# A change to a kernel

A Trainium2 kernel in Tile for eight cores. Each change is traced through the code before it is run; then its result is given, and at the end why.

## The inputs

From the reference program:

~~~python
kernel_name = 'mk_audio_tower_d2_tok_audfeat4096_r4_3700bc'
~~~

The reference program's inputs, by name, type and shape, before any split over the cores:

~~~text
x: bfloat16 [16, 64, 2048]
L0_tok_conv_in_w: bfloat16 [128, 64, 7]
L0_tok_dw_w: bfloat16 [128, 1, 5]
L0_tok_dw_b: bfloat16 [128]
L0_tok_pw_w: bfloat16 [128, 128, 1]
L0_tok_gn1_w: bfloat16 [128]
L0_tok_gn1_b: bfloat16 [128]
L0_tok_gn2_w: bfloat16 [128]
L0_tok_gn2_b: bfloat16 [128]
L0_attn_Wq: bfloat16 [4096, 1024]
L0_attn_Wk: bfloat16 [1024, 1024]
L0_attn_Wv: bfloat16 [1024, 1024]
L0_attn_Wo: bfloat16 [1024, 4096]
L0_ffn_route_w: bfloat16 [8, 1024]
L0_ffn_A: bfloat16 [8, 16, 1024]
L0_ffn_Bw: bfloat16 [8, 1024, 16]
L1_ffn_W: bfloat16 [1024, 1024]
L1_ffn_b: bfloat16 [1024]
L1_ffn_Wq: bfloat16 [256, 1024]
L1_ffn_Wk: bfloat16 [256, 1024]
L1_ffn_A: bfloat16 [8, 16, 1024]
L1_ffn_Bm: bfloat16 [8, 1024, 16]
~~~

## The kernel

This version passes the check below.

~~~python
import contextlib
import itertools
import ml_dtypes
import numpy as np
import concourse.bass as bass
import concourse.tile as tile
from concourse import mybir
from concourse.libnrt import PhysicalAddress, get_dma_mask_from_physical, logical_to_physical_core_id
F32 = mybir.dt.float32
BF = mybir.dt.bfloat16
I32 = mybir.dt.int32
U32 = mybir.dt.uint32
ALU = mybir.AluOpType
ACT = mybir.ActivationFunctionType
AX = mybir.AxisListType
GROUPS = [list(range(8))]
ALL = ("core_a", "core_b", "hbm")
EPS = 1e-5
RSQRT_MAGIC = 520030195.48
RSQRT_C0 = (0.5 * 0.5 ** (1.0 / 3.0)) ** (1.0 / 3.0)
D = 1024
def input_shard_spec():
    return {
        "x": (ALL, None, None),
        "L0_attn_Wq": (ALL, None),
        "L0_attn_Wk": (ALL, None),
        "L0_attn_Wv": (ALL, None),
        "L0_attn_Wo": (None, ALL),
        "L0_ffn_A": (ALL, None, None),
        "L0_ffn_Bw": (None, ALL, None),
        "L1_ffn_W": (ALL, None),
        "L1_ffn_Wq": (ALL, None),
        "L1_ffn_Wk": (ALL, None),
        "L1_ffn_A": (ALL, None, None),
        "L1_ffn_Bm": (None, ALL, None),
    }
def _consts():
    bf = ml_dtypes.bfloat16
    t = np.arange(128, dtype=np.float64)
    inv = 1.0 / 500000.0 ** (np.arange(0, 128, 2, dtype=np.float64) / 128)
    ang = np.concatenate([inv, inv])[:, None] * t[None, :]
    cos, sin = np.cos(ang) * 128.0 ** -0.25, np.sin(ang) * 128.0 ** -0.25
    sgn = np.where(np.arange(128) < 64, 1.0, -1.0)[:, None]
    sq = np.concatenate([np.eye(128), cos, sin * sgn], axis=1)
    n = np.arange(512)
    even, odd = np.arange(0, 512, 2), np.arange(1, 512, 2)
    cols = []
    for f in (even, odd):
        th = 2 * np.pi * ((n[:, None] * f[None, :]) % D) / D
        fc, fs = np.cos(th), np.sin(th)
        if f[0] == 0:
            fc[:, 0] = (-1.0) ** n
        cols += [fc, fs]
    fwd = np.concatenate(cols, axis=1).reshape(4, 128, D).transpose(1, 0, 2).reshape(128, 4 * D)
    lag = np.arange(1, 513)
    f = np.concatenate([even, odd])
    inv_c = np.cos(2 * np.pi * ((f[:, None] * lag[None, :]) % D) / D) * (2.0 / D)
    inv_c[0] = (-1.0) ** lag / D
    inv_c = inv_c.reshape(4, 128, 512).transpose(1, 0, 2).reshape(128, 2048)
    return sq.astype(bf), fwd.astype(bf), inv_c.astype(bf)
def kernel(tc, ins, outs):
    nc = tc.nc
    out = outs[0]
    sq_np, fwd_np, inv_np = _consts()
    sq_d = nc.inline_tensor(sq_np, name="c_sq")
    fwd_d = nc.inline_tensor(fwd_np, name="c_fwd")
    inv_d = nc.inline_tensor(inv_np, name="c_inv")
    zd = [nc.dram_tensor(f"zd{b}", [128 * 2048, 1], BF) for b in range(2)]
    with (
        tc.sbuf_pool(name="const", bufs=1) as cp,
        tc.sbuf_pool(name="big", bufs=1) as big,
        tc.sbuf_pool(name="src", bufs=1) as sp,
        tc.sbuf_pool(name="keep", bufs=1) as kp,
        tc.sbuf_pool(name="small", bufs=4) as sm,
        tc.psum_pool(name="ps", bufs=6) as pm,
        tc.psum_pool(name="pt", bufs=2) as pt,
    ):
        def psum():
            return pm.tile([128, 512], F32, name="m", tag="m")
        def psum_t():
            return pt.tile([128, 1024], BF, name="t", tag="t")
        def rsqrt_steps(z, v, neg_var=False):
            ve = sm.tile([128, 1], F32, name="ve")
            t = sm.tile([128, 1], F32, name="tt")
            if neg_var:
                nc.vector.tensor_scalar(ve[:], v, 0.0, EPS, ALU.min, ALU.subtract)
            else:
                nc.vector.tensor_scalar(ve[:], v, -1.0, EPS, ALU.mult, ALU.subtract)
            yield
            nc.vector.tensor_scalar(z[:].bitcast(I32), ve[:].bitcast(I32), -0.5, RSQRT_MAGIC, ALU.mult, ALU.add)
            yield
            c = RSQRT_C0
            for _ in range(2):
                nc.vector.scalar_tensor_tensor(t[:], z[:], ve[:], z[:], ALU.mult, ALU.mult)
                yield
                nc.vector.scalar_tensor_tensor(z[:], t[:], 3.0 * c * c, z[:], ALU.add, ALU.mult)
                yield
                c = 2.0 * c ** 3
        def rsqrt(v, neg_var=False):
            z = sm.tile([128, 1], F32, name="z")
            run(rsqrt_steps(z, v, neg_var))
            return z
        def run(*gens):
            live = list(gens)
            while live:
                live = [g for g in live if next(g, live) is not live]
        def transpose8(xn, dst3, both=False):
            for half in range(2):
                p = psum_t()
                for k in range(4):
                    c = half * 512 + k * 128
                    nc.tensor.transpose(p[:, k * 128:(k + 1) * 128], xn[:, c:c + 128], ident)
                copy = nc.scalar.copy if half and not both else nc.vector.tensor_copy
                copy(dst3[:, half * 4:half * 4 + 4, :], p[:, 0:512].rearrange("p (k t) -> p k t", k=4))
        x2t = kp.tile([128, 2, 2056], BF, name="x2t", tag="x2")
        nc.vector.memset(x2t[:, :, 0:4], 0.0)
        nc.vector.memset(x2t[:, :, 2048:2056], 0.0)
        warm = cp.tile([1, 2], F32, name="warm")
        nc.vector.memset(warm[:], 0.0)
        wz = kp.tile([128, 512], BF, name="wz", tag="pe", bufs=3)
        nc.gpsimd.memset(wz[:], 0.0)
        csq = cp.tile([128, 384], BF, name="csq")
        nc.sync.dma_start(csq[:, 0:128], sq_d[:, 0:128])
        wc = kp.tile([128, 64, 7], BF, name="wc", tag="qb", bufs=2)
        nc.scalar.dma_start(wc[:], ins["L0_tok_conv_in_w"][:, :, :])
        nc.sync.dma_start(x2t[0:64, 0, 3:2051], ins["x"][0, :, :])
        nc.scalar.dma_start(x2t[64:128, 0, 2:2050], ins["x"][0, :, :])
        pw = kp.tile([128, 128], BF, name="pw")
        nc.scalar.dma_start(pw[:], ins["L0_tok_pw_w"][:, :, 0])
        kvraw = kp.tile([128, 2, 1024], BF, name="kvraw", tag="v")
        nc.sync.dma_start(kvraw[:, 0, :], ins["L0_attn_Wk"][:, :])
        nc.scalar.dma_start(kvraw[:, 1, :], ins["L0_attn_Wv"][:, :])
        nc.sync.dma_start(x2t[0:64, 1, 3:2051], ins["x"][1, :, :])
        nc.scalar.dma_start(x2t[64:128, 1, 2:2050], ins["x"][1, :, :])
        nc.sync.dma_start(csq[:, 128:384], sq_d[:, 128:384])
        ident = csq[:, 0:128]
        cosT = csq[:, 128:256]
        sinS = csq[:, 256:384]
        dww = cp.tile([128, 5], BF, name="dww")
        nc.gpsimd.dma_start(dww[:], ins["L0_tok_dw_w"][:, 0, :])
        prm = cp.tile([128, 5], BF, name="prm")
        for i, nm in enumerate(["dw_b", "gn1_w", "gn1_b", "gn2_w", "gn2_b"]):
            nc.gpsimd.dma_start(prm[:, i:i + 1], ins[f"L0_tok_{nm}"][:].rearrange("(p o) -> p o", o=1))
        oT0 = sp.tile([128, 8192 // 2], BF, name="oT0", tag="oT0")
        qraw = oT0[:].rearrange("p (a f) -> p a f", a=4)
        for i in range(2):
            nc.sync.dma_start(qraw[:, 2 * i:2 * i + 2, :], ins["L0_attn_Wq"][i * 256:(i + 1) * 256, :].rearrange("(a p) f -> p a f", p=128))
        bw_raw = kp.tile([128, 2, 8, 16], BF, name="bw_raw")
        for i, nm in enumerate(["L0_ffn_Bw", "L1_ffn_Bm"]):
            nc.scalar.dma_start(bw_raw[:, i, :, :], ins[nm].rearrange("e o r -> o e r"))
        wraw = kp.tile([128, 1024], BF, name="wraw", tag="xn", bufs=2)
        nc.sync.dma_start(wraw[:], ins["L1_ffn_W"][:, :])
        fraw = kp.tile([128, 1024], BF, name="fraw", tag="xn", bufs=2)
        nc.gpsimd.dma_start(fraw[0:32, :], ins["L1_ffn_Wq"][:, :])
        nc.gpsimd.dma_start(fraw[32:64, :], ins["L1_ffn_Wk"][:, :])
        nc.gpsimd.dma_start(fraw[64:80, :], ins["L1_ffn_A"][0, :, :])
        nc.gpsimd.dma_start(fraw[80:96, :], ins["L0_ffn_A"][0, :, :])
        rw_raw = kp.tile([64, 128], BF, name="rw_raw")
        nc.scalar.dma_start(rw_raw[:], ins["L0_ffn_route_w"].rearrange("e (k p) -> (e k) p", p=128))
        prf = cp.tile([128, 5], F32, name="prf")
        ones = cp.tile([128, 128], F32, name="ones")
        nc.vector.memset(ones[:], 1.0 / 128.0)
        iota8 = cp.tile([128, 8], F32, name="iota8")
        nc.gpsimd.iota(iota8[:], pattern=[[1, 8]], base=0, channel_multiplier=0, allow_small_or_imprecise_dtypes=True)
        rowoff = cp.tile([128, 2], F32, name="rowoff")
        nc.gpsimd.iota(rowoff[:], pattern=[[1022, 2]], base=1, channel_multiplier=2048, allow_small_or_imprecise_dtypes=True)
        nc.gpsimd.tensor_copy(prf[:], prm[:])
        mA = big.tile([128, 10, 8, 128], BF, name="mA", tag="O0")
        oraw = mA[:, 6:10].rearrange("p a k o -> p (a k o)").rearrange("p (c d) -> p c d", c=8)
        mKV = mA[:, 0:2]
        mQ = mA[:, 2:6]
        mO = sp.tile([128, 4, 1024], BF, name="mO", tag="mO")
        mL = sp.tile([128, 2048], BF, name="mL", tag="mL")
        def wtrans(dst, raw, evac=None):
            p = psum_t()
            for k in range(8):
                nc.tensor.transpose(p[:, k * 128:(k + 1) * 128], raw(k), ident)
            done = lambda evac: evac(dst, p[:].rearrange("p (k o) -> p k o", k=8))
            return done(evac) if evac else done
        def sends(items):
            with tc.collective(replica_groups=GROUPS, shared_outs=[d for d, _ in items], sems=len(items)) as cc:
                incs = [
                    cc.remote_dma_broadcast_einops(d, s, remote_sem=sem, repeat="R p f -> S p R f")
                    for (d, s), sem in zip(items, cc.sems)
                ]
                for (d, _), sem, inc in zip(items, cc.sems, incs):
                    cc.wait_inc(sem, inc, acquire=[d])
        eKV = big.tile([128, 8, 2048], BF, name="eKV", tag="KV")
        eQ = [big.tile([128, 8, 2048], BF, name=f"eQ{i}", tag=f"Q{i}") for i in range(2)]
        eO = [None, None]
        def group_affine(mv, gamma, beta, s, bb, bias=None, idle=0):
            if bias is not None:
                nc.vector.tensor_tensor(mv[:, 0:1], mv[:, 0:1], bias, ALU.add)
                yield
            nc.vector.scalar_tensor_tensor(mv[:, 1:2], mv[:, 0:1], mv[:, 0:1], mv[:, 1:2], ALU.mult, ALU.add)
            p = psum_t()[:].bitcast(F32)
            for _ in range(idle):
                nc.tensor.matmul(p[:, 256:512], wz[:, 0:128], wz[:, 0:256], start=True, stop=True)
            nc.tensor.matmul(p[:, 0:2], ones[:], mv[:], start=True, stop=True)
            yield
            tot = sm.tile([128, 2], F32, name="tot")
            nc.vector.tensor_copy(tot[:], p[:, 0:2])
            yield
            var = sm.tile([128, 1], F32, name="var")
            nc.vector.scalar_tensor_tensor(var[:], tot[:, 0:1], tot[:, 0:1], tot[:, 1:2], ALU.mult, ALU.subtract)
            shift = sm.tile([128, 1], F32, name="shift")
            if bias is not None:
                nc.vector.tensor_tensor(shift[:], bias, tot[:, 0:1], ALU.subtract)
            else:
                nc.vector.tensor_scalar(shift[:], tot[:, 0:1], -1.0, None, ALU.mult)
            yield
            r = sm.tile([128, 1], F32, name="z")
            steps = rsqrt_steps(r, var[:], neg_var=True)
            next(steps)
            nc.vector.tensor_tensor(shift[:], shift[:], gamma, ALU.mult)
            yield
            yield from steps
            nc.vector.tensor_tensor(s[:], r[:], gamma, ALU.mult)
            nc.vector.scalar_tensor_tensor(bb[:], shift[:], r[:], beta, ALU.mult, ALU.add)
        h = [None, None]
        m0 = cp.tile([128, 2], F32, name="m0")
        one = cp.tile([128, 128], BF, name="one")
        nc.gpsimd.memset(one[:], 1.0)
        def conv1_mm(b, c, p):
            for m in range(4):
                nc.tensor.matmul(p[:], wcT[:, m, :], x2t[:, b, c * 512 + 2 * m:c * 512 + 2 * m + 512], start=(m == 0), stop=(m == 3))
        def affine_tiles():
            return sm.tile([128, 1], F32, name="gs"), sm.tile([128, 1], F32, name="gb")
        def conv1_gn(mv, s, bb):
            return group_affine(mv, prf[:, 1:2], prf[:, 2:3], s, bb)
        def conv1_pad(b):
            g = kp.tile([128, 2, 1028], BF, name=f"g{b}", tag=f"g{b}")
            nc.vector.memset(g[:, :, 0:1], 0.0)
            nc.vector.memset(g[:, :, 1025:1028], 0.0)
            return g
        def conv1_act(g, pc, s, bb, cs):
            for c in cs:
                nc.scalar.activation(
                    g[:, :, 256 * c + 1:256 * c + 257], pc[c][:].rearrange("p (t r) -> p r t", r=2),
                    ACT.Gelu, bias=bb[:], scale=s[:])
        def conv2_mm(g, c, p):
            for k in range(5):
                o = c * 512 + k // 2
                nc.tensor.matmul(p[:], w2[:, k, :], g[:, k % 2, o:o + 512], start=(k == 0), stop=(k == 4))
        def warmup(n):
            p = psum_t()[:].bitcast(F32)
            for _ in range(n):
                nc.tensor.matmul(p[:], wz[:, 0:128], wz[:], start=True, stop=True)
        def bn(st, i, p):
            nc.vector.bn_stats(st[:, i, :], p[:])
        def bn_sum(st, n):
            mv = sm.tile([128, 2], F32, name="mv")
            nc.vector.bn_aggr(mv[:], st[:, 0:n, :].rearrange("p a b -> p (a b)"))
            return mv
        def conv2_gn(mv, s, bb, idle=0):
            return group_affine(mv, prf[:, 3:4], prf[:, 4:5], s, bb, cbias[:], idle)
        def conv2_act(b, pc, s, bb):
            h[b] = kp.tile([128, 1024], F32, name=f"h{b}", tag=f"h{b}")
            for c in range(2):
                nc.scalar.activation(h[b][:, c * 512:(c + 1) * 512], pc[c][:], ACT.Gelu, bias=bb[:], scale=s[:])
        def norm(b, xn):
            sn = sm.tile([128, 2, 6], F32, name="sn")
            for c in range(2):
                nc.vector.bn_stats(sn[:, c, :], h[b][:, c * 512:(c + 1) * 512])
                yield
            mv = bn_sum(sn, 2)
            nc.gpsimd.tensor_copy(m0[:, b:b + 1], mv[:, 0:1])
            yield
            r = sm.tile([128, 1], F32, name="z")
            yield from rsqrt_steps(r, mv[:, 1:2])
            for c in range(2):
                cols = slice(c * 512, (c + 1) * 512)
                nc.vector.tensor_scalar(xn[:, cols], h[b][:, cols], mv[:, 0:1], r[:], ALU.subtract, ALU.mult)
        def qtrans(a, evac):
            wtrans(mQ[:, a], lambda k: qraw[:, a, k * 128:(k + 1) * 128], evac)
        def otrans(i, evac):
            wtrans(mO[:, i, :].rearrange("p (k o) -> p k o", k=8), lambda k: oraw[:, k, i * 128:(i + 1) * 128], evac)
        dve, act = nc.vector.tensor_copy, nc.scalar.copy
        PE_ORDER = {mybir.EngineType.PE}
        ORDERED = {mybir.EngineType.PE, mybir.EngineType.Activation, mybir.EngineType.DVE}
        kvv = eKV[:].rearrange("p r (a k d) -> p r a k d", a=2, k=8)
        lo, hi = slice(0, 64), slice(64, 128)
        turn = itertools.count()
        def rotate(dst, xb, add):
            k = next(turn) % 2
            xc, sw = tmp[:, 2 * k], tmp[:, 2 * k + 1]
            nc.vector.tensor_tensor(xc, xb, cosT.unsqueeze(1).to_broadcast([128, 4, 128]), ALU.mult)
            for src, to in ((lo, hi), (hi, lo)):
                nc.vector.tensor_tensor(sw[to], xb[src], sinS[src].unsqueeze(1).to_broadcast([64, 4, 128]), ALU.mult)
            add(dst, xc, sw, ALU.add)
        def rope_q(p):
            qb = kp.tile([128, 4, 128], BF, name="qb", tag="qb", bufs=2)
            nc.scalar.copy(qb[:], p[:].rearrange("p (a t) -> p a t", a=4))
            qr = kp.tile([128, 4, 128], BF, name="qr", tag="qr", bufs=6)
            return qr, lambda: rotate(qr[:], qb[:], nc.gpsimd.tensor_tensor)
        def kproj_mm(p, b, j, heads):
            for i in heads:
                for k in range(8):
                    nc.tensor.matmul(p[:, i * 128:(i + 1) * 128], kvv[:, 4 * j + i, 0, k, :], xnT[:, k, b * 128:(b + 1) * 128], start=(k == 0), stop=(k == 7))
        def kproj_out(p):
            kb = kp.tile([128, 4, 128], BF, name="kb", tag="qb", bufs=2)
            nc.scalar.copy(kb[:], p[:].rearrange("p (a t) -> p a t", a=4))
            return kb
        def kproj(b, j):
            p = psum()
            kproj_mm(p, b, j, range(4))
            return kproj_out(p)
        def krope(b, j, kb):
            rotate(kr[:, 4 * j:4 * j + 4, b * 128:(b + 1) * 128], kb[:], nc.vector.tensor_tensor)
        def vproj(b, j):
            p = psum()
            for k in range(8):
                nc.tensor.matmul(p[:].rearrange("p (r d) -> p r d", r=4), xnT[:, k, b * 128:(b + 1) * 128], kvv[:, 4 * j:4 * j + 4, 1, k, :], start=(k == 0), stop=(k == 7))
            nc.scalar.copy(v[:, b, 4 * j:4 * j + 4, :], p[:].rearrange("p (r d) -> p r d", r=4))
        def qproj(n, gp):
            i, gq = divmod(n, 2)
            qv = eQ[i // 2][:].rearrange("p r (a k d) -> p r a k d", a=2, k=8)
            p = psum()
            for j in range(2):
                for k in range(8):
                    nc.tensor.matmul(p[:, j * 256:(j + 1) * 256], qv[:, 4 * gq + 2 * gp + j, i % 2, k, :], xnT[:, k, :], start=(k == 0), stop=(k == 7))
            return p
        def scores(n, b, parts):
            gq = n % 2
            ps = psum()
            for j in range(4):
                sl = slice(2 * (j % 2) + b, 2 * (j % 2) + b + 1)
                nc.tensor.matmul(ps[:, j * 128:(j + 1) * 128], parts[j // 2][:, sl, :].rearrange("p a t -> p (a t)"), kr[:, 4 * gq + j, b * 128:(b + 1) * 128], start=True, stop=True)
            nm = sm.tile([128, 4], F32, name="nm")
            nc.vector.tensor_reduce(nm[:], ps[:].rearrange("p (j t) -> p j t", j=4), axis=AX.X, op=ALU.max, negate=True)
            return ps, nm
        def exps(ps, nm):
            pe = kp.tile([128, 4, 128], BF, name="pe", tag="pe", bufs=3)
            su = sm.tile([128, 4], F32, name="su")
            for j in range(4):
                nc.scalar.activation(pe[:, j, :], ps[:, j * 128:(j + 1) * 128], ACT.Exp, bias=nm[:, j:j + 1], accum_out=su[:, j:j + 1])
            return pe, su
        def normalize(b, pe, su):
            nc.vector.reciprocal(su[:], su[:])
            if not b:
                for j in range(4):
                    nc.vector.tensor_scalar(pe[:, j, :], pe[:, j, :], su[:, j:j + 1], None, ALU.mult)
            else:
                nc.gpsimd.tensor_tensor(pe[:], pe[:], su[:].unsqueeze(2).to_broadcast([128, 4, 128]), ALU.mult)
        def ptrans(pe):
            pp = psum_t()
            for j in range(4):
                nc.tensor.transpose(pp[:, j * 128:(j + 1) * 128], pe[:, j, :], ident)
            peT = kp.tile([128, 4, 128], BF, name="peT", bufs=2)
            nc.vector.tensor_copy(peT[:], pp[:, 0:512].rearrange("p (j t) -> p j t", j=4))
            return peT
        def av(n, b, peT, pv=None):
            i, gq = divmod(n, 2)
            pv = pv or psum()
            for j in range(4):
                nc.tensor.matmul(pv[:, j * 128:(j + 1) * 128], v[:, b, 4 * gq + j, :], peT[:, j, :], start=True, stop=True)
            nc.scalar.copy(oT[b][:, i, 4 * gq:4 * gq + 4, :], pv[:].rearrange("p (j t) -> p j t", j=4))
        def omm(p, b, c, heads, blocks=range(4), whole=True):
            for j in blocks:
                if heads[0] == (0, 0):
                    d = 512 * c + 128 * j
                    nc.tensor.matmul(p[:, j * 128:(j + 1) * 128], h0c[b][:, d:d + 128], ident, start=(j == 0 or not whole), stop=False, skip_group_check=whole)
            for i, g in heads:
                ov = eO[i // 2][:].rearrange("p r (a d) -> p r a d", a=2)
                for j in blocks:
                    d = 512 * c + 128 * j
                    nc.tensor.matmul(p[:, j * 128:(j + 1) * 128], ov[:, g, i % 2, d:d + 128], oT[b][:, i, g, :], start=False, stop=(i == 3 and g == 7), skip_group_check=whole)
        def xt_tile(b):
            x2 = kp.tile([128, 2, 8, 128], BF, name=f"xt{b}", tag=f"g{b}")
            return x2[:, 0], x2[:, 1].rearrange("p (a k) t -> p a (k t)", a=2)
        def absorb(b, k):
            xt, ab, pz, pr, ss = state[b]
            nc.tensor.matmul(pr[:, 128:137], xt[:, k, :], rT[:, :, k], start=(k == 0), stop=(k == 7), skip_group_check=True)
            nc.tensor.matmul(pz[k // 4][:, k % 4 * 128:(k % 4 + 1) * 128], xt[:, k, :], ident, start=(k % 4 == 0), stop=False, skip_group_check=True)
            nc.tensor.matmul(pr[:, 0:128].rearrange("p (r e) -> p r e", r=8), xt[:, k, :], lx[:, :, k, 80:96], start=False, stop=(k == 7), skip_group_check=True)
            for i, (lo_, hi_) in enumerate(((0, 512), (0, 384), (384, 512))):
                if k == (3, 6, 7)[i]:
                    nc.scalar.activation(junk[b][:, lo_:hi_], pz[i > 0][:, lo_:hi_], ACT.Square, accum_out=ss[:, i:i + 1])
            if k > 3:
                for i, op in enumerate((ALU.add, ALU.subtract)):
                    nc.gpsimd.tensor_tensor(ab[:, i, (k - 4) * 128:(k - 3) * 128], xt[:, k - 4, :], xt[:, k, :], op)
        def open_state(b):
            xt, ab = xt_tile(b) if b else xt0
            state[b] = xt, ab, [psum() for _ in range(2)], psum(), sm.tile([128, 3], F32, name="ss3")
        def oproj(b):
            open_state(b)
            xt = state[b][0]
            todo = [divmod(k, 8) for k in range(32)]
            for k in range(8):
                if k % 4 == 0:
                    p = psum()
                for q in range(2):
                    omm(p, b, k // 4, todo[16 * q:16 * q + 16], [k % 4], whole=False)
                    if q == 0 and k:
                        absorb(b, k - 1)
                    if q == 0:
                        yield 1.2, 0.0
                evac = nc.scalar.copy if k % 2 == 0 else nc.vector.tensor_copy
                evac(xt[:, k, :], p[:, k % 4 * 128:(k % 4 + 1) * 128])
                yield 1.1, 0.0
        with tc.manual_schedule(engines=ORDERED):
            nc.scalar.activation(warm[:, 1:2], warm[:, 0:1], ACT.Gelu)
            pwarm = psum()
            for _ in range(5):
                nc.tensor.matmul(pwarm[:], wz[:, 0:128], wz[:], start=True, stop=True)
            wcp = kp.tile([128, 4, 2, 64], BF, name="wcp", tag="pe", bufs=3)
            nc.vector.memset(wcp[:, 3, 1, :], 0.0)
            wcv = wc[:].rearrange("p c k -> p k c")
            nc.vector.tensor_copy(wcp[:, 0:3, :, :], wcv[:, 0:6, :].rearrange("p (m k) c -> p m k c", k=2))
            nc.vector.tensor_copy(wcp[:, 3, 0, :], wcv[:, 6, :])
            wcT = kp.tile([128, 4, 128], BF, name="wcT", tag="pe", bufs=3)
            pwt = psum_t()
            for m in range(4):
                nc.tensor.transpose(pwt[:, m * 128:(m + 1) * 128], wcp[:, m, :, :].rearrange("p k c -> p (k c)"), ident)
            nc.vector.tensor_copy(wcT[:], pwt[:, 0:512].rearrange("p (m o) -> p m o", m=4))
            st = [[sm.tile([128, 4, 6], F32, name="st") for _ in range(2)] for _ in range(2)]
            p0 = [psum() for _ in range(4)]
            p1 = [psum() for _ in range(2)]
            for c in range(4):
                conv1_mm(0, c, p0[c])
                bn(st[0][0], c, p0[c])
            wtrans(mKV[:, 0], lambda k: kvraw[:, 0, k * 128:(k + 1) * 128], act)
            s0 = affine_tiles()
            gn = conv1_gn(bn_sum(st[0][0], 4), *s0)
            next(gn)
            wtrans(mKV[:, 1], lambda k: kvraw[:, 1, k * 128:(k + 1) * 128], act)
            pwt = psum_t()
            nc.tensor.transpose(pwt[:, 0:128], pw[:], ident)
            pwT = kp.tile([128, 128], BF, name="pwT")
            act(pwT[:], pwt[:, 0:128])
            w2 = kp.tile([128, 5, 128], BF, name="w2")
            for k in range(5):
                nc.gpsimd.tensor_scalar(w2[:, k, :], pwT[:], dww[:, k:k + 1], 1.0, ALU.mult, ALU.mult)
            for c in range(2):
                conv1_mm(1, c, p1[c])
            run(gn)
            g0, g1 = conv1_pad(0), conv1_pad(1)
            conv1_act(g0, p0, *s0, range(4))
            pcb = psum_t()[:].bitcast(F32)
            nc.tensor.matmul(pcb[:, 0:1], pwT[:], prm[:, 0:1], start=True, stop=True)
            cbias = cp.tile([128, 1], F32, name="cbias")
            act(cbias[:], pcb[:, 0:1])
            qtrans(0, act)
            for c in range(2):
                bn(st[1][0], c, p1[c])
            nc.vector.memset(oraw[:, :, 0:1], 0.0)
            for j in range(2):
                nc.sync.dma_start(oraw[:, 4 * j:4 * j + 4, :], ins["L0_attn_Wo"][j * 512:(j + 1) * 512, :].rearrange("(c p) d -> p c d", p=128))
            q0 = [psum() for _ in range(2)]
            p1 += [psum() for _ in range(2)]
            for c in range(2):
                conv2_mm(g0, c, q0[c])
                bn(st[0][1], c, q0[c])
            qtrans(1, act)
            t0 = affine_tiles()
            gn = conv2_gn(bn_sum(st[0][1], 2), *t0, idle=4)
            next(gn)
            next(gn)
            for c in (2, 3):
                conv1_mm(1, c, p1[c])
            run(gn)
            for c in (2, 3):
                bn(st[1][0], c, p1[c])
            conv2_act(0, q0, *t0)
            qtrans(2, act)
            sends([(eKV[:], mKV.rearrange("p a k d -> p (a k d)")), (eQ[0][:], mQ[:, 0:2].rearrange("p a k d -> p (a k d)"))])
            warmup(4)
            s1 = affine_tiles()
            gn = conv1_gn(bn_sum(st[1][0], 4), *s1)
            wtrans(mL[:, 0:1024].rearrange("p (k o) -> p k o", k=8), lambda k: wraw[:, k * 128:(k + 1) * 128], act)
            xn0 = kp.tile([128, 1024], BF, name="xn", tag="xn", bufs=2)
            nrm = norm(0, xn0)
            next(gn)
            next(nrm)
            warmup(9)
            run(nrm, gn)
            conv1_act(g1, p1, *s1, (0,))
            xnT = kp.tile([128, 8, 256], BF, name="xnT", tag="xnT")
            transpose8(xn0[:], xnT[:, :, 0:128], both=True)
            conv1_act(g1, p1, *s1, (1, 2, 3))
            kr = kp.tile([128, 8, 256], BF, name="kr", tag="g0")
            tmp = kp.tile([128, 4, 4, 128], BF, name="tmp", tag="g1")
            v = kp.tile([128, 2, 8, 128], BF, name="v", tag="v")
            pk = psum()
            kproj_mm(pk, 0, 0, (0, 1))
            q1 = [psum() for _ in range(2)]
            for c in range(2):
                conv2_mm(g1, c, q1[c])
                bn(st[1][1], c, q1[c])
            kproj_mm(pk, 0, 0, (2, 3))
            kk = kproj_out(pk)
            t1 = affine_tiles()
            gn = conv2_gn(bn_sum(st[1][1], 2), *t1)
            qtrans(3, act)
            sends([(eQ[1][:], mQ[:, 2:4].rearrange("p a k d -> p (a k d)"))])
            next(gn)
            next(gn)
            kk2 = kproj(0, 1)
            run(gn)
            pwt = psum_t()
            for k in range(8):
                nc.tensor.transpose(pwt[:, k * 96:(k + 1) * 96], fraw[0:96, k * 128:(k + 1) * 128], ident[0:96, 0:96])
            conv2_act(1, q1, *t1)
            act(mL[:, 1024:1792], pwt[:, 0:768])
            vproj(0, 0)
            otrans(0, act)
            otrans(1, act)
            vproj(0, 1)
            xn1 = kp.tile([128, 1024], BF, name="xn", tag="xn", bufs=2)
            run(norm(1, xn1))
            transpose8(xn1[:], xnT[:, :, 128:256], both=True)
            nc.scalar.activation(warm[:, 1:2], warm[:, 0:1], ACT.Exp)
            krope(0, 0, kk)
            krope(0, 1, kk2)
        with tc.manual_schedule(engines=PE_ORDER):
            k10 = kproj(1, 0)
            k11 = kproj(1, 1)
            krope(1, 0, k10)
            otrans(2, act)
            otrans(3, act)
            krope(1, 1, k11)
            h0c = [kp.tile([128, 1024], BF, name="h0c", tag="xn", bufs=2) for _ in range(2)]
            for b in range(2):
                nc.gpsimd.tensor_scalar(h0c[b][:], h[b][:], m0[:, b:b + 1], None, ALU.subtract)
            eO[0] = big.tile([128, 8, 2048], BF, name="eO0", tag="O0")
            sends([(eO[0][:], mO[:, 0:2].rearrange("p a d -> p (a d)"))])
            parts = {n: [None, None] for n in range(8)}
            for gp in range(2):
                parts[0][gp], turn_q = rope_q(qproj(0, gp))
                turn_q()
            pwt = psum_t()
            for i in range(2):
                nc.tensor.transpose(pwt[:, i * 128:(i + 1) * 128], bw_raw[:, i, :, :].rearrange("p e r -> p (e r)"), ident)
            nc.tensor.transpose(pwt[:, 256:320], rw_raw[:], ident[0:64, 0:64])
            act(mL[:, 1792:2048], pwt[:, 0:256])
            rT = cp.tile([128, 9, 8], BF, name="rT")
            nc.gpsimd.memset(rT[:, 8, :], -1.0 / D)
            act(rT[:, 0:8, :], pwt[:, 256:320].rearrange("p (e k) -> p e k", e=8))
            for j in range(2):
                vproj(1, j)
            eO[1] = big.tile([128, 8, 2048], BF, name="eO1", tag="KV")
            sends([(eO[1][:], mO[:, 2:4].rearrange("p a d -> p (a d)"))])
            for gp in range(2):
                parts[1][gp], turn_q = rope_q(qproj(1, gp))
                if not gp:
                    turn_q()
            oT1 = kp.tile([128, 4, 8, 128], BF, name="oT1", tag="x2")
            oTa = sp.tile([128, 4, 8, 128], BF, name="oTa", tag="oT0")
            oT = [oTa, oT1]
            state = [None, None]
        with tc.manual_schedule(engines=ORDERED):
            peT = None
            po = [None, None]
            for n in range(8):
                raw = [scores(n, b, parts[n]) for b in range(2)]
                pes = [exps(*r) for r in raw]
                if turn_q:
                    turn_q()
                turn_q = turn_q0 = None
                if n < 6:
                    p = qproj(n + 2, 0)
                    parts[n + 2][0], turn_q0 = rope_q(p)
                    p = qproj(n + 2, 1)
                else:
                    c = n - 6
                    po[c] = psum()
                    todo = [(i, g) for i in range(2) for g in range(8)]
                    omm(po[c], 0, c, todo[:12])
                for b in range(2):
                    normalize(b, *pes[b])
                if turn_q0:
                    turn_q0()
                peT_ = []
                for b in range(2):
                    if peT:
                        av(n - 1, b, peT[b], psum_t()[:].bitcast(F32) if n > 5 else None)
                    if n < 6 and not b:
                        parts[n + 2][1], turn_q = rope_q(p)
                    peT_.append(ptrans(pes[b][0]))
                    if n > 5 and not b:
                        omm(po[c], 0, c, todo[12:])
                peT = peT_
                if n == 1:
                    eL = big.tile([128, 8, 2048], BF, name="eL", tag="Q0")
                    sends([(eL[:], mL[:])])
            omm(po[0], 0, 0, [(2, g) for g in range(8)])
            for b in range(2):
                av(7, b, peT[b], psum_t()[:].bitcast(F32))
            omm(po[1], 0, 1, [(2, g) for g in range(8)])
            xt0 = xt_tile(0)
            for c in range(2):
                omm(po[c], 0, c, [(3, g) for g in range(8)])
                dve(xt0[0][:, 4 * c:4 * c + 4, :], po[c][:].rearrange("p (k t) -> p k t", k=4))
        tbl = big.tile([128, 16, 1024], BF, name="tbl", tag="Q1")
        brow = kp.tile([128, 1024], BF, name="brow", tag="xnT")
        nc.sync.dma_start(brow[:], ins["L1_ffn_b"][:].rearrange("(o d) -> o d", o=1).to_broadcast([128, 1024]))
        nc.sync.dma_start(tbl[:, 0:4, :], fwd_d[:, :].rearrange("p (k f) -> p k f", k=4))
        nc.sync.dma_start(tbl[:, 4:6, :], inv_d[:, :].rearrange("p (k f) -> p k f", k=2))
        itab = tbl[:, 4:6, :].rearrange("p a (j f) -> p (a j) f", j=2)
        lbf = tbl[:, 6, :].rearrange("p (a f) -> p a f", a=2)
        pats0 = tbl[:, 7:10, :]
        zrow = [tbl[:, 12 + b, :] for b in range(2)]
        junk = [tbl[:, 14 + b, :] for b in range(2)]
        lw = eL[:, :, 0:1024].rearrange("p r (k o) -> p r k o", k=8)
        lx = eL[:, :, 1024:1792].rearrange("p r (k o) -> p r k o", k=8)
        lb0 = eL[:, :, 1792:1920]
        lb1 = eL[:, :, 1920:2048]
        def square_sum(b, x, bias=0.0):
            ss = sm.tile([128, 1], F32, name="ss")
            nc.scalar.activation(junk[b], x, ACT.Square, bias=bias, accum_out=ss[:])
            return ss
        def inv_var(ss, scale=1.0):
            r2 = sm.tile([128, 1], F32, name="r2")
            nc.vector.tensor_scalar(r2[:], ss[:], 1.0 / (D * scale), EPS / scale, ALU.mult, ALU.add)
            nc.vector.reciprocal(r2[:], r2[:])
            return r2
        def inv_std(ss):
            ve = sm.tile([128, 1], F32, name="var")
            nc.vector.tensor_scalar(ve[:], ss[:], -1.0 / D, None, ALU.mult)
            return rsqrt(ve[:], neg_var=True)
        def experts_T(wh):
            hT = kp.tile([128, 128], BF, name="hT", tag="peT", bufs=2)
            p = psum_t()
            nc.tensor.transpose(p[:, 0:128], wh, ident)
            nc.vector.tensor_copy(hT[:], p[:, 0:128])
            return hT
        def late(b):
            if not b:
                open_state(b)
                for k in range(7):
                    absorb(b, k)
            absorb(b, 7)
            xt, ab, pz, pr, ss = state[b]
            nmp = sm.tile([128, 1], F32, name="nmp")
            nc.vector.tensor_copy(nmp[:], pr[:, 136:137])
            lg = sm.tile([128, 8], F32, name="lg")
            nc.vector.scalar_tensor_tensor(lg[:], wsum[:, 128:136], nmp[:], pr[:, 128:136], ALU.mult, ALU.add)
            m8 = sm.tile([128, 8], F32, name="m8")
            i8 = sm.tile([128, 8], U32, name="i8")
            nc.vector.max(m8[:], lg[:])
            nc.vector.max_index(i8[:], m8[:], lg[:])
            hot = sm.tile([128, 8], F32, name="hot")
            nc.vector.tensor_tensor(hot[:], iota8[:], i8[:, 0:1].to_broadcast([128, 8]), ALU.is_equal)
            ah = kp.tile([128, 128], F32, name="ah", tag="qb", bufs=2)
            nc.vector.scalar_tensor_tensor(ah[:], wsum[:, 0:128], nmp[:], pr[:, 0:128], ALU.mult, ALU.add)
            s2 = sm.tile([128, 1], F32, name="s2")
            nc.vector.tensor_scalar(s2[:], ss[:, 0:1], ss[:, 1:2], 1.0 / D, ALU.add, ALU.mult)
            nc.vector.scalar_tensor_tensor(s2[:], nmp[:], nmp[:], s2[:], ALU.mult, ALU.subtract)
            r2 = sm.tile([128, 1], F32, name="r2")
            nc.vector.scalar_tensor_tensor(r2[:], ss[:, 2:3], 1.0 / D, s2[:], ALU.mult, ALU.subtract)
            nc.vector.tensor_scalar(r2[:], r2[:], 0.0, EPS, ALU.max, ALU.add)
            nc.vector.reciprocal(r2[:], r2[:])
            tw = sm.tile([128, 1], F32, name="tw")
            nc.vector.tensor_tensor(tw[:], m8[:, 0:1], r2[:], ALU.mult)
            wh = kp.tile([128, 8, 16], BF, name="wh", tag="qr", bufs=6)
            nc.vector.scalar_tensor_tensor(wh[:], ah[:].rearrange("p (e r) -> p e r", e=8), tw[:], hot[:].unsqueeze(2).to_broadcast([128, 8, 16]), ALU.mult, ALU.mult)
            yield 0.3 if b else 1.6, 1.7
            hT = experts_T(wh[:].rearrange("p e r -> p (e r)"))
            yield 0.1, 0.4
            z = zrow[b]
            zrows = zd[b][:, :].rearrange("(p n) o -> p (n o)", p=128).rearrange("p (a f) -> p a f", a=2)
            def fold(i):
                p = psum()
                for k in range(4):
                    nc.tensor.matmul(p[:, k * 128:(k + 1) * 128], lbf[:, i, k * 128:(k + 1) * 128], hT[:], start=True, stop=True)
                nc.vector.tensor_tensor(ab[:, i, :], ab[:, i, :], p[:], ALU.add)
            fold(0)
            for c in range(2):
                cols = slice(c * 512, (c + 1) * 512)
                nc.tensor.matmul(pz[c][:].rearrange("p (r o) -> p r o", r=4), hT[:], lb0[:, 4 * c:4 * c + 4, :], start=False, stop=True, skip_group_check=True)
                nc.scalar.activation(z[:, cols], pz[c][:], ACT.Identity, bias=nmp[:])
                nc.scalar.dma_start(zrows[:, :, cols], z[:, cols].unsqueeze(1).to_broadcast([128, 2, 512]))
                if not c:
                    fold(1)
            p = psum()
            nc.tensor.matmul(p[:, 0:1], hT[:], lbm[:], start=True, stop=True)
            mean = cp.tile([128, 1], F32, name=f"mean{b}")
            nc.vector.scalar_tensor_tensor(mean[:], p[:, 0:1], nmp[:], m0[:, b:b + 1], ALU.subtract, ALU.add)
            yield 1.2, 0.0
            pw2 = kp.tile([128, 512], BF, name="pw2", tag="qr", bufs=6)
            for i in range(2):
                p = psum()
                for j in range(4):
                    f0 = i * 512 + j * 128
                    for k in range(4):
                        nc.tensor.matmul(p[:, j * 128:(j + 1) * 128], tbl[:, k, f0:f0 + 128], ab[:, i, k * 128:(k + 1) * 128], start=(k == 0), stop=(k == 3))
                sq = sqt[:, b, i, :]
                nc.scalar.square(sq, p[:])
                nc.vector.tensor_tensor(pw2[:, i * 256:(i + 1) * 256], sq[:, 0:256], sq[:, 256:512], ALU.add)
                yield 1.05, 1.1 * i
            ss = square_sum(b, z)
            p = psum()
            for j in range(4):
                nc.tensor.matmul(p[:], pw2[:, j * 128:(j + 1) * 128], itab[:, j, :], start=(j == 0), stop=(j == 3))
            m8 = sm.tile([128, 8], F32, name="m8")
            i8 = sm.tile([128, 8], U32, name="i8")
            nc.vector.max(m8[:], p[:, 0:511])
            nc.vector.max_index(i8[:], m8[:], p[:, 0:511])
            io = sm.tile([128, 6], U32, name="io")
            nc.vector.tensor_scalar(io[:, 0:2], i8[:, 0:2], rowoff[:, 0:1], None, ALU.add)
            nc.vector.tensor_scalar(io[:, 3:5], i8[:, 0:2], -1.0, rowoff[:, 1:2], ALU.mult, ALU.add)
            pat = pats[b]
            def gather(k, to, op=ALU.bypass):
                nc.gpsimd.indirect_dma_start(pat[:, to, :], None, zd[b][:, :], bass.IndirectOffsetOnAxis(ap=io[:, k:k + 1], axis=0), compute_op=op)
            gather(0, 0)
            gather(1, 1)
            far = sm.tile([128, 2], F32, name="far")
            nc.vector.tensor_scalar(far[:, 0:1], i8[:, 2:3], -1.0, 511.0, ALU.mult, ALU.add)
            nc.vector.tensor_copy(far[:, 1:2], p[:, 511:512])
            nc.vector.scalar_tensor_tensor(far[:, 0:1], far[:, 1:2], m8[:, 2:3], far[:, 0:1], ALU.is_gt, ALU.mult)
            nc.vector.tensor_scalar(io[:, 2:3], i8[:, 2:3], far[:, 0:1], rowoff[:, 0:1], ALU.add, ALU.add)
            gather(2, 2)
            gather(3, 0, ALU.add)
            gather(4, 1, ALU.add)
            r2 = inv_var(ss)
            r = inv_std(ss)
            v = sm.tile([128, 6], F32, name="v6")
            nc.vector.tensor_copy(v[:, 0:1], ss[:])
            nc.vector.tensor_tensor(v[:, 1:2], m8[:, 2:3], far[:, 1:2], ALU.max)
            nc.vector.tensor_copy(v[:, 2:6].rearrange("p (s k) -> p s k", s=2), m8[:, 0:2].unsqueeze(1).to_broadcast([128, 2, 2]))
            nm = sm.tile([128, 1], F32, name="nm1")
            nc.vector.tensor_reduce(nm[:], v[:], axis=AX.X, op=ALU.max, negate=True)
            nc.vector.tensor_tensor(nm[:], nm[:], r2[:], ALU.mult)
            ew = sm.tile([128, 6], F32, name="ew")
            sw = sm.tile([128, 1], F32, name="sw")
            nc.scalar.activation(ew[:], v[:], ACT.Exp, bias=nm[:], scale=r2[:], accum_out=sw[:])
            nc.vector.reciprocal(sw[:], sw[:])
            nc.vector.tensor_tensor(sw[:], sw[:], r[:], ALU.mult)
            nc.vector.tensor_scalar(ew[:], ew[:], sw[:], None, ALU.mult)
            nc.vector.tensor_scalar(ew[:, 0:1], ew[:, 0:1], 1.0, None, ALU.add)
            dg = dgt[:, b]
            for k in range(4):
                nc.vector.tensor_scalar(dg[:, k, :], ident, ew[:, k:k + 1], None, ALU.mult)
            yield 1.1, 3.5
            pT = [psum() for _ in range(2)]
            for k in range(4):
                src = (z, pat[:, 2, :], pat[:, 0, :], pat[:, 1, :])[k]
                for d in range(8):
                    nc.tensor.matmul(pT[d // 4][:, (d % 4) * 128:(d % 4 + 1) * 128], src[:, d * 128:(d + 1) * 128], dg[:, k, :], start=(k == 0 and d % 4 == 0), stop=(k == 3), skip_group_check=True)
                if k < 3:
                    yield 0.53, (0.0, 2.6, 0.45)[k]
            for half in range(2):
                cp_ = nc.scalar.copy if half else nc.vector.tensor_copy
                cp_(xt[:, half * 4:half * 4 + 4, :], pT[half][:].rearrange("p (k t) -> p k t", k=4))
            yield 0.53, 0.8
            p = psum_t()
            for k in range(8):
                nc.tensor.transpose(p[:, k * 128:(k + 1) * 128], xt[:, k, :], ident)
            ss = square_sum(b, p[:])
            if b:
                nc.vector.scalar_tensor_tensor(h[b][:], p[:], mean[:], brow[:], ALU.add, ALU.add)
            else:
                nc.scalar.activation(h[b][:], p[:], ACT.Identity, bias=mean[:])
                nc.gpsimd.tensor_tensor(h[b][:], h[b][:], brow[:], ALU.add)
            yield 0.53, 0.0
            p = psum()
            for k in range(8):
                nc.tensor.matmul(p[:].rearrange("p (r o) -> p r o", r=8), xt[:, k, :], lx[:, :, k, 0:64], start=(k == 0), stop=(k == 7))
                if k == 3:
                    yield 1.05, 0.0
            p3 = p[:].rearrange("p (r a o) -> p r a o", r=8, a=2)
            q = kp.tile([128, 8, 32], F32, name="q", tag="qb", bufs=2)
            nc.scalar.copy(q[:], p3[:, :, 0, :])
            nc.vector.tensor_tensor(q[:], q[:], p3[:, :, 1, :], ALU.mult)
            s = sm.tile([128, 8], F32, name="s8")
            nc.vector.tensor_reduce(s[:], q[:], axis=AX.X, op=ALU.add)
            nm = sm.tile([128, 1], F32, name="nm1")
            nc.vector.tensor_reduce(nm[:], s[:], axis=AX.X, op=ALU.max, negate=True)
            r2 = inv_var(ss, 1.0 / float(np.sqrt(32.0)))
            nc.vector.tensor_tensor(nm[:], nm[:], r2[:], ALU.mult)
            su = sm.tile([128, 1], F32, name="su1")
            nc.scalar.activation(s[:], s[:], ACT.Exp, bias=nm[:], scale=r2[:], accum_out=su[:])
            nc.vector.reciprocal(su[:], su[:])
            pa = psum()
            for k in range(8):
                nc.tensor.matmul(pa[:, 0:128].rearrange("p (r o) -> p r o", r=8), xt[:, k, :], lx[:, :, k, 64:80], start=(k == 0), stop=(k == 7))
            wh = kp.tile([128, 8, 16], BF, name="wh", tag="qr", bufs=6)
            nc.vector.scalar_tensor_tensor(wh[:], pa[:, 0:128].rearrange("p (e r) -> p e r", e=8), su[:], s[:].unsqueeze(2).to_broadcast([128, 8, 16]), ALU.mult, ALU.mult)
            r = inv_std(ss)
            yield 1.6, 0.0
            pw_ = [psum() for _ in range(2)]
            pv = [t[:].rearrange("p (r o) -> p r o", r=4) for t in pw_]
            def dense(c, ks):
                for k in ks:
                    nc.tensor.matmul(pv[c], xt[:, k, :], lw[:, 4 * c:4 * c + 4, k, :], start=(k == 0), stop=False)
            def finish(c):
                nc.tensor.matmul(pv[c], hT[:], lb1[:, 4 * c:4 * c + 4, :], start=False, stop=True)
                nc.vector.scalar_tensor_tensor(obt[:, b, c, :], pw_[c][:], r[:], h[b][:, c * 512:(c + 1) * 512], ALU.mult, ALU.add)
            dense(0, range(4))
            yield 1.05, 0.0
            dense(0, range(4, 8))
            yield 1.05, 0.0
            hT = experts_T(wh[:].rearrange("p e r -> p (e r)"))
            dense(1, range(2))
            finish(0)
            yield 0.9, 0.0
            dense(1, range(2, 4))
            yield 0.5, 0.0
            dense(1, range(4, 8))
            finish(1)
            yield 1.3, 0.0
        ov = out[:, :, :].rearrange("(r two) s d -> two s r d", two=2)
        def send_out(cc, b):
            for arm in tc.SwitchCoreId([mybir.EngineType.Pool, mybir.EngineType.SP], n=128):
                me = arm.logical % 8
                ids = [logical_to_physical_core_id(arm.logical - me + r, 0) for r in range(8)]
                masks = [get_dma_mask_from_physical(i, ids[0]) for i in ids]
                root = PhysicalAddress.from_phys(ids[0])
                if not me:
                    cc.wait_entry_barrier(synchronizes=[ogt[:]])
                    if not b:
                        seen = sm.tile([1, 2], BF, name="seen")
                        nc.sync.dma_start(seen[:], pats[1][0:1, 1, 0:2])
                for c in range(2):
                    cols = slice(c * 512, (c + 1) * 512)
                    if me:
                        cc.remote_dma(ogt[:, b, c, me, :], obt[:, b, c, :], remote_sem=cc.sems[2 * b + c], local_sem=None,
                                      pid=root.pnc, routing_id=root.rid, dma_engine_mask=masks[me])
                    else:
                        nc.sync.dma_start(ov[b][:, 0, cols], obt[:, b, c, :])
                        cc.wait_inc(cc.sems[2 * b + c], sum(bin(m).count("1") for m in masks[1:]), acquire=[ogt[:, b, c]])
                        nc.sync.dma_start(ov[b][:, 1:8, cols], ogt[:, b, c, 1:8])
        with contextlib.ExitStack() as stack:
            stack.enter_context(tc.manual_schedule(engines=PE_ORDER))
            sqt = sp.tile([128, 2, 2, 512], F32, name="sqt", tag="mO")
            dgt = sp.tile([128, 2, 4, 128], BF, name="dgt", tag="mL")
            obt = kp.tile([128, 2, 2, 512], BF, name="obt", tag="v")
            lbs = sm.tile([128, 1], F32, name="lbs")
            nc.vector.tensor_reduce(lbs[:], lb0, axis=AX.XY, op=ALU.add)
            lbm = cp.tile([128, 1], BF, name="lbm")
            nc.vector.tensor_scalar(lbm[:], lbs[:], 1.0 / D, None, ALU.mult)
            nc.vector.tensor_scalar(lb0, lb0, lbm[:], None, ALU.subtract)
            for i, op in enumerate((ALU.add, ALU.subtract)):
                nc.gpsimd.tensor_tensor(lbf[:, i, :].rearrange("p (r o) -> p r o", r=4), lb0[:, 0:4, :], lb0[:, 4:8, :], op)
            wsum = cp.tile([128, 136], F32, name="wsum")
            p = psum()
            for k in range(8):
                nc.tensor.matmul(p[:, 0:128].rearrange("p (r e) -> p r e", r=8), one[:], lx[:, :, k, 80:96], start=(k == 0), stop=False, skip_group_check=True)
                nc.tensor.matmul(p[:, 128:136], one[:], rT[:, 0:8, k], start=False, stop=(k == 7), skip_group_check=True)
            nc.scalar.copy(wsum[:], p[:, 0:136])
            o1, l0, l1 = oproj(1), late(0), late(1)
            now, live, pats, done_o = 0.0, {"l0": 0.6}, [pats0], False
            gens = {"l0": l0, "l1": l1}
            steps, ended = {"l0": 0, "l1": 0}, []
            while live or not done_o:
                ready = [k for k in ("l1", "l0") if k in live and live[k] <= now and (done_o or steps[k] < 6)]
                if not ready and not done_o:
                    st = next(o1, None)
                    if st is None:
                        done_o = True
                        live["l1"] = now + 0.4
                        pats.append(big.tile([128, 3, 1024], BF, name="pats", tag="O0"))
                        ogt = big.tile([128, 2, 2, 8, 512], BF, name="ogt", tag="KV")
                        cc = stack.enter_context(tc.collective(replica_groups=GROUPS, shared_outs=[ogt[:]], sems=4))
                    else:
                        now += st[0]
                    continue
                k = ready[0] if ready else min(live, key=live.get)
                now = max(now, live[k])
                with tc.high_priority(offset=400) if k == "l1" and steps[k] < 3 else contextlib.nullcontext():
                    st = next(gens[k], None)
                if st is None:
                    del live[k]
                    ended.append(int(k[1]))
                else:
                    now += st[0]
                    live[k] = now + st[1]
                    steps[k] += 1
                if ended and (steps["l1"] > 5 or "l1" not in live):
                    for e in ended:
                        send_out(cc, e)
                    ended = []
~~~

## The check

Each version is built for the chip and then run in the instruction-level simulator with its race detector on. The run must end, and the outputs must be finite and agree with the reference within bounds. A version can fail by a data race, a semaphore race, a deadlock, NaN or inf, wrong values, a read of memory that it has not written, or a refusal by the build. The simulator fills memory that was never written with NaN and refuses most reads of bytes that still belong to an earlier tile. Tile gives a tile its slot at its first write; tiles of one tag take their slots in the order in which the code first writes them, while other ready work may be reordered; a deadlock over slots is found when the kernel is built.

## Change 1, to the kernel above

~~~diff
--- before.py
+++ after.py
@@ -370,6 +370,8 @@
             return x2[:, 0], x2[:, 1].rearrange("p (a k) t -> p a (k t)", a=2)
         def absorb(b, k):
             xt, ab, pz, pr, ss = state[b]
+            if k % 4 == 0:
+                pz.append(psum())
             nc.tensor.matmul(pr[:, 128:137], xt[:, k, :], rT[:, :, k], start=(k == 0), stop=(k == 7), skip_group_check=True)
             nc.tensor.matmul(pz[k // 4][:, k % 4 * 128:(k % 4 + 1) * 128], xt[:, k, :], ident, start=(k % 4 == 0), stop=False, skip_group_check=True)
             nc.tensor.matmul(pr[:, 0:128].rearrange("p (r e) -> p r e", r=8), xt[:, k, :], lx[:, :, k, 80:96], start=False, stop=(k == 7), skip_group_check=True)
@@ -381,14 +383,13 @@
                     nc.gpsimd.tensor_tensor(ab[:, i, (k - 4) * 128:(k - 3) * 128], xt[:, k - 4, :], xt[:, k, :], op)
         def open_state(b):
             xt, ab = xt_tile(b) if b else xt0
-            state[b] = xt, ab, [psum() for _ in range(2)], psum(), sm.tile([128, 3], F32, name="ss3")
+            state[b] = xt, ab, [], psum(), sm.tile([128, 3], F32, name="ss3")
         def oproj(b):
             open_state(b)
             xt = state[b][0]
             todo = [divmod(k, 8) for k in range(32)]
             for k in range(8):
-                if k % 4 == 0:
-                    p = psum()
+                p = psum_t()[:].bitcast(F32)
                 for q in range(2):
                     omm(p, b, k // 4, todo[16 * q:16 * q + 16], [k % 4], whole=False)
                     if q == 0 and k:
~~~

### Trace

1. The hunks in order.
   - `absorb`: `if k % 4 == 0: pz.append(psum())`, a tag "m" tile (6 banks) requested at k=0 and k=4.
   - `open_state`: the third tuple entry changes from two `psum()` tiles to an empty list.
   - `oproj`: `p` becomes `psum_t()[:].bitcast(F32)` on every trip (tag "t", 2 banks). Before, it was one "m" tile per four trips.

2. Is `pz` long enough wherever it is indexed? `absorb` unpacks the same list object that `state[b]` holds, so an append persists.
   - For b=0, `late(0)` runs k=0..6, then 7. The list has length 1 for k=0..3 and length 2 from k=4.
   - `pz[k // 4]` uses index 0 for k=0..3 and index 1 for k=4..7.
   - The `Square` reads `pz[i > 0]` at k=3 (index 0), 6 and 7 (index 1).
   - For b=1, oproj trips k=1..7 call `absorb(1, 0..6)`, and `late(1)` calls `absorb(1, 7)`. Appends fall on trips 1 and 5.
   - `late` unpacks `pz` after `absorb(b, 7)` and uses `pz[c]` for c=0,1. Both entries exist, once each.

3. Does the later request move the "m" slots? A slot is given at first write. In both versions the first writes run `pr` (the `pr[:, 128:137]` matmul), then `pz[0]` at k=0, then `pz[1]` at k=4. The order is unchanged; only oproj's two "m" tiles disappear from the sequence.

4. Shape of the new `p`. A [128,1024] BF tile is 2048 bytes per partition, so the F32 view is [128,512], exactly one bank. `omm` writes `p[:, j * 128:(j + 1) * 128]` with j = k%4, at most column 512. The evacuation reads `p[:, k % 4 * 128:(k % 4 + 1) * 128]`, the same columns. On trip 0 these are 0:128, on trip 5 128:256, on trip 7 384:512. Nothing unwritten is read.

5. Accumulation. With `whole=False`, q=0 opens with heads[0]==(0,0), so the `h0c` matmul has `start=True`; 16 adds follow. For q=1 heads[0] is (2,0), so no second start is issued, and (3,7) carries stop. The Trainium skill's PSUM page says a first matmul clears the written bits of its whole bank. Could a foreign start land in this bank between q=0 and q=1? `absorb` and the folds use "m" banks, and a "t" tile live at the same time has the other bank. No clear falls inside the group, and leftovers from an earlier bf16 transpose in the columns that the start writes are overwritten by it.

6. Can two "t" banks deadlock? PE is ordered by the code, so the interleaving follows the `now` loop.
   - First trip: k=0 q=0, now=1.2. `late(0)` step 0 requests no "t" tile, now=2.8, due at 4.5.
   - k=0 finishes and is evacuated at 3.9; k=1 q=0 runs to 5.1 with `p(1)` open.
   - Step 1 then calls `experts_T`: one "t" tile. It takes the bank other than `p(1)`, waiting at most for the evacuation of `p(0)`, whose PE inputs were issued earlier.
   - k=1 q=1 needs no new bank. `p(2)` needs `p(1)` evacuated or the `hT` copy done, both fed by earlier PE work.
   - Steps 2 to 5 of `late(0)` request only `psum()`. `steps[k] < 6` then holds it until `done_o`, before its next `psum_t()`.
   - Last trip: k=7 has only `p(6)` and `p(7)`. No cycle.

7. "m" pressure at the tightest point. At `fold(0)`, `pz` of b=0 has 2, and `pr` and `pz[0]` of b=1 have 2. `pr` of b=0 is released after its vector reads. One fold tile makes 5 and a second makes 6, with each fold released by a vector add. `pz[1]` of b=1 is first written on trip 5, after the b=0 pair has been drained by `ACT.Identity`. The demand is below the previous one by oproj's tile.

8. Is the earlier holder of the "t" banks safe? `av(7, ...)` used them as F32 views and drained them by `nc.scalar.copy(oT[b]...)`. The first omm trip reads `oT[1]`, and Tile orders the reuse of the slots.

9. Operand legality: `nc.scalar.copy` and `nc.vector.tensor_copy` read fp32 PSUM and write bf16 SBUF, which both engines may do. The matmul output is fp32 through the view, as in `av`. Consecutive trips in different banks leave PE writing one bank while the other is read; any reuse carries a dependency on the evacuation.

10. Weighing: the list indexing closes, the "m" order is kept with less demand, and the groups stay whole. The riskiest access is the first write of `p(k)` into a "t" bank shared with `experts_T`; `evac(xt[:, k, :], p[...])` and the `hT` copy release those banks without needing later PE work. The forecast is a pass.

Verdict before the run: it passes the check (chance of passing: 93 in 100).

### Result

The version passed the check.

## Why change 1 passed

A near version deadlocked:

~~~text
concourse.bass_interp.DeadlockException: Deadlock detected!
Tile ogt_2525 (needed by I-2526, InstRemoteDMABroadcastHostgenTriggerAnt from kernel.py::854) is waiting for a slot of tag 'KV' of pool 'big' (bufs=1); all of that tag's slots are held by eO1_894.
Tile m_2167 (needed by I-2168, InstMatmult from kernel.py::665) is waiting for a slot of tag 'm' (without tag= or offset=, a tile's tag is its name) of pool 'ps' (bufs=6); all of that tag's slots are held by m_2024, m_2026, m_2028, m_2029, m_2047, m_2048.
If the tiles on a line above must be live at the same time, raise bufs= for their tag or give some of them another tag.
[cut]
~~~

From that version to this one:

~~~diff
--- before.py
+++ after.py
@@ -371,4 +371,6 @@
         def absorb(b, k):
             xt, ab, pz, pr, ss = state[b]
+            if k % 4 == 0:
+                pz.append(psum())
             nc.tensor.matmul(pr[:, 128:137], xt[:, k, :], rT[:, :, k], start=(k == 0), stop=(k == 7), skip_group_check=True)
             nc.tensor.matmul(pz[k // 4][:, k % 4 * 128:(k % 4 + 1) * 128], xt[:, k, :], ident, start=(k % 4 == 0), stop=False, skip_group_check=True)
@@ -382,12 +384,11 @@
         def open_state(b):
             xt, ab = xt_tile(b) if b else xt0
-            state[b] = xt, ab, [psum() for _ in range(2)], psum(), sm.tile([128, 3], F32, name="ss3")
+            state[b] = xt, ab, [], psum(), sm.tile([128, 3], F32, name="ss3")
         def oproj(b):
             open_state(b)
             xt = state[b][0]
             todo = [divmod(k, 8) for k in range(32)]
-            ps = [psum() for _ in range(2)]
             for k in range(8):
-                p = ps[k % 2]
+                p = psum_t()[:].bitcast(F32)
                 for q in range(2):
                     omm(p, b, k // 4, todo[16 * q:16 * q + 16], [k % 4], whole=False)
~~~

The place most likely to break is the count of "m" banks (`bufs=6`) when `late(0)` reaches `fold(0)`, because PE follows code order. There b=0 still holds both `pz` tiles, whose closing matmuls stand after the fold, and b=1 holds `pr` and `pz[0]` from `absorb(1, 0)`. That is four, so a fold tile, or two folds, fits within six.

`p = psum_t()[:].bitcast(F32)` keeps this right: oproj's blocks take "t" banks and none of the six.

The near version had `ps = [psum() for _ in range(2)]`, reused through `p = ps[k % 2]`. Both stay held until late trips, which makes 2 + 2 + 2 = 6. The message's holders fit when tiles and instructions are numbered in code order: m_2024 and m_2026 are b=1's first `pz` and its `pr`, m_2028 and m_2029 the two `ps`, and m_2047 and m_2048 b=0's `pz`. By the same count the waiting m_2167 is the `p` of `fold(0)`. The `pz` of b=0 closes only behind that matmul, and `ps` only in later oproj matmuls, so nothing frees a slot. `ogt` waiting on eO1 is a consequence: oproj never finishes reading `eO`.

The rule, from the message: a tile waits while all slots of its tag are held. The code's order on PE makes the wait endless.

On a chip. No chip run of this version is shown, and a pass in the simulator leaves that open.

The trace in hindsight. Step 7 decided it: it counts four held "m" banks at `fold(0)` and at most six with both folds, which is the place where the near version stuck. Step 6 closes the new risk, two "t" banks shared with `experts_T`; its times 2.8, 4.5, 3.9 and 5.1 recount correctly from the yields. Step 7's remark that demand falls by oproj's tile also holds: the earlier kernel held five there, so its first fold already made six. The result settles the doubt over the "t" slots for this build.

To carry over. When accumulator tiles move between PSUM tags under a fixed PE order, count the tiles of each tag still open at every interleaved first write. A tile reused across loop trips stays held until its last trip, and when every holder of the tag is freed only by work behind the waiting matmul, that is a deadlock.
